# A change to a kernel

A Trainium2 kernel in raw Bass for eight cores. Each change is traced through the code before it is run; then its result is given, and at the end why.

## The inputs

From the reference program:

~~~python
kernel_name = 'mk_hybrid_d1_jaxref_1024_9b812c'
~~~

The reference program's inputs, by name, type and shape, before any split over the cores:

~~~text
L0_attn_a_x: float32 [8, 4096, 1024]
L0_attn_a_Wq: float32 [1024, 1024]
L0_attn_a_bq: float32 [1024]
L0_attn_a_Wk: float32 [1024, 1024]
L0_attn_a_bk: float32 [1024]
L0_attn_a_Wv: float32 [1024, 1024]
L0_attn_a_bv: float32 [1024]
L0_attn_a_Wo: float32 [1024, 1024]
L0_attn_a_bo: float32 [1024]
L0_attn_b_Wq: float32 [1024, 1024]
L0_attn_b_Wk: float32 [1024, 192]
L0_attn_b_Wv: float32 [1024, 192]
L0_attn_b_key_decoder: float32 [32, 16, 3, 2]
L0_attn_b_value_decoder: float32 [16, 192, 64]
L0_attn_b_Wproj: float32 [1024, 1024]
L0_ffn_w1: float32 [1024, 4096]
L0_ffn_b1: float32 [4096]
L0_ffn_w2: float32 [4096, 1024]
L0_ffn_b2: float32 [1024]
~~~

## The kernel

This version passes the check below. Parts that the changes do not touch are left out, as marked.

~~~python
import numpy as np
import ml_dtypes
from contextlib import ExitStack
import concourse.bass as bass
import concourse.mybir as mybir
from concourse.bass_utils import run_bass_kernel_spmd
F32 = mybir.dt.float32
BF16 = mybir.dt.bfloat16
AF = mybir.ActivationFunctionType
ALU = mybir.AluOpType
BFNP = ml_dtypes.bfloat16
D = 1024
S = 4096
NT = 8
NC = 8
H = 16
HD = 64
# ... lines 18 to 20 left out
NJ = 32
EPS = 1e-5
class Kern:
    def __init__(self, nc, stack):
# ... lines 25 to 28 left out
        self.wloads = [0] * 33
        E = stack.enter_context
        self.xT = nc.dram_tensor("xT", [D, S], F32, kind="ExternalInput")
        self.outT = nc.dram_tensor("outT", [D, S], F32, kind="ExternalOutput")
# ... lines 33 to 39 stand in the diff
        di = {}
# ... lines 41 to 47 stand in the diff
        ]:
            di[name] = nc.dram_tensor(name, shape, F32, kind="ExternalInput")
        for name, shape in [("COSR", [128, S]), ("SINR", [128, S]),
                            ("SEL2", [2, 128]), ("TRIM", [128, 128])]:
            di[name] = nc.dram_tensor(name, shape, BF16, kind="ExternalInput")
        self.di = di
        self.xnt = [E(nc.sbuf_tensor(f"xnt{t}", [128, S], BF16)) for t in range(NT)]
# ... lines 55 to 67 stand in the diff
        return self.sems[name]
    def wsem(self, i):
        return self.sem(f"w_loaded{i}")
def feat(dram, c0, width=512):
    return dram[:, c0:c0 + width].rearrange("(t p) s -> p t s", p=128)
def chunked(buf, width=512):
    return buf[:, :].rearrange("p (t s) -> p t s", s=width)
def stage_end(k):
    k.stage += 1
    done = k.sem("stage_done")
    nc = k.nc
    nc.tensor.drain().then_inc(done, 1)
    nc.scalar.drain().then_inc(done, 1)
    nc.vector.drain().then_inc(done, 1)
    nc.gpsimd.drain().then_inc(done, 1)
    nc.sync.drain().then_inc(done, 1)
    nc.tensor.wait_ge(done, 5 * k.stage)
    nc.scalar.wait_ge(done, 5 * k.stage)
    nc.vector.wait_ge(done, 5 * k.stage)
    nc.gpsimd.wait_ge(done, 5 * k.stage)
    nc.sync.wait_ge(done, 5 * k.stage)
def const_sp(k):
    q = k.nc.sync
# ... lines 91 to 104 stand in the diff
    t = k.nc.tensor
    r_mean, r_var, r_rstd = rows
    t.wait_ge(k.sem("ln_cast"), i + 1)
    for f in range(NT):
        t.matmul(pst[0:1, :], k.ones_c16[:, :], xb[:, f * 512:(f + 1) * 512],
                 start=(f == 0), stop=(f == NT - 1))
    t.wait_ge(k.sem("ln_square"), i + 1)
    for f in range(NT):
        ins = t.matmul(pst[32:33, :], k.ones_c16[:, :], xsq[:, f * 512:(f + 1) * 512],
                       start=(f == 0), stop=(f == NT - 1))
    ins.then_inc(k.sem("ln_sums"), 1)
    t.wait_ge(k.sem("ln_rows"), i + 1)
    t.matmul(pbm[:, :], k.ones_rf[:, :], r_mean[:, :], start=True, stop=True)
    t.wait_ge(k.sem("ln_rstd"), i + 1)
    t.matmul(pbr[:, :], k.ones_rf[:, :], r_rstd[:, :],
             start=True, stop=True).then_inc(k.sem("ln_bcast"), 1)
def ln_act(k, i, src, xsq, rows):
    a = k.nc.scalar
    r_mean, r_var, r_rstd = rows
    a.activation(xsq[:, :], src[:, :], AF.Square).then_inc(k.sem("ln_square"), 1)
    a.wait_ge(k.sem("ln_rows"), i + 1)
    a.activation(r_rstd[:, :], r_var[:, :], AF.Ln)
    a.drain()
    a.activation(r_rstd[:, :], r_rstd[:, :], AF.Exp, scale=-0.5).then_inc(k.sem("ln_rstd"), 1)
def ln_dve(k, i, src, xb, pst, pbm, pbr, rows, c0):
    v = k.nc.vector
    r_mean, r_var, r_rstd = rows
    v.drain()
    v.tensor_copy(xb[:, :], src[:, :]).then_inc(k.sem("ln_cast"), 1)
    v.wait_ge(k.sem("ln_sums"), i + 1)
    v.tensor_single_scalar(r_mean[:, :], pst[0:1, :], 1.0 / D, ALU.mult)
    v.tensor_scalar(r_var[:, :], pst[32:33, :], 1.0 / D, EPS, op0=ALU.mult, op1=ALU.add)
    v.drain()
    v.tensor_tensor(r_rstd[:, :], r_mean[:, :], r_mean[:, :], ALU.mult)
    v.drain()
    v.tensor_tensor(r_var[:, :], r_var[:, :], r_rstd[:, :],
                    ALU.subtract).then_inc(k.sem("ln_rows"), 1)
    v.wait_ge(k.sem("ln_bcast"), i + 1)
    for f in range(NT):
        fs = slice(f * 512, (f + 1) * 512)
        v.tensor_tensor(xb[:, fs], src[:, fs], pbm[:, :], ALU.subtract)
    v.drain()
    for f in range(NT):
        ins = v.tensor_tensor(k.xnt[f][:, c0:c0 + 512], xb[:, f * 512:(f + 1) * 512],
                              pbr[:, :], ALU.mult)
    ins.then_inc(k.sem("ln_done"), 1)
def ln0_sp(k, m):
    q = k.nc.sync
    for ch in range(8):
        b = ch % 2
        if ch >= 2:
            q.wait_ge(k.sem("ln_done"), ch - 1)
        q.dma_start(chunked(m["xf"][b]), feat(k.xT, ch * 512)).then_inc(k.sem(f"x_in{b}"), 16)
def ln0_pe(k, m):
    k.nc.tensor.wait_ge(k.sem("ones_set"), 1)
    for ch in range(8):
# ... lines 161 to 163 left out
    for ch in range(8):
# ... lines 165 to 168 left out
    for ch in range(8):
# ... lines 170 to 173 left out
def ln0(k):
    nc = k.nc
    with ExitStack() as p:
        E = p.enter_context
        m = {
            "xf": [E(nc.sbuf_tensor(f"p0_xf{i}", [128, NT * 512], F32)) for i in range(2)],
            "xb": [E(nc.sbuf_tensor(f"p0_xb{i}", [128, NT * 512], BF16)) for i in range(2)],
            "xsq": [E(nc.sbuf_tensor(f"p0_xsq{i}", [128, NT * 512], BF16)) for i in range(2)],
            "rows": [(E(nc.sbuf_tensor(f"p0_rm{i}", [1, 512], F32)),
                      E(nc.sbuf_tensor(f"p0_rv{i}", [1, 512], F32)),
                      E(nc.sbuf_tensor(f"p0_rs{i}", [1, 512], F32))) for i in range(2)],
            "pst": [E(nc.psum_tensor(f"p0_pstats{i}", [33, 512], F32)) for i in range(2)],
            "pbm": [E(nc.psum_tensor(f"p0_pbm{i}", [128, 512], F32)) for i in range(2)],
# ... lines 187 to 193 stand in the diff
        ln0_act(k, m)
        ln0_dve(k, m)
    stage_end(k)
# ... lines 197 to 208 stand in the diff
        for tt in range(NT):
            sl = slice((ch * 8 + tt) * 128, (ch * 8 + tt) * 128 + 128)
            for half in range(2):
                n = (ch * 8 + tt) * 2 + half
                hs = slice(half * 512, half * 512 + 512)
                if n >= 2:
                    t.wait_ge(k.sem("k_acted"), n - 1)
                for kt in range(NT):
                    if n == 0:
                        t.wait_ge(k.wsem(kt), k.wloads[kt])
                    t.matmul(m["ppk"][half][:, :], k.xnt[kt][:, sl], m["wka"][kt][:, hs],
                             start=(kt == 0), stop=False)
                if n == 0:
                    t.wait_ge(k.wsem(16), k.wloads[16])
# ... lines 223 to 226 left out
                for kt in range(NT):
                    if n == 0:
                        t.wait_ge(k.wsem(8 + kt), k.wloads[8 + kt])
                    t.matmul(m["ppv"][half][:, :], k.xnt[kt][:, sl], m["wva"][kt][:, hs],
                             start=(kt == 0), stop=False)
                if n == 0:
                    t.wait_ge(k.wsem(17), k.wloads[17])
# ... lines 234 to 237 left out
        for dt in range(NT):
            for eh in range(2):
# ... lines 240 to 242 left out
                for tt in range(NT):
                    ins = t.matmul(m["pkv"][eh][:, :],
# ... lines 245 to 247 left out
                ins.then_inc(k.sem("pkv_full"), 1)
        for tt in range(NT):
            for eh in range(2):
                ins = t.matmul(m["pks"][eh][:, :], k.ones_c16[:, :],
# ... lines 252 to 260 left out
def kv_dve(k, m):
    v = k.nc.vector
    for ch in range(4):
        if ch > 0:
            v.wait_ge(k.sem("kbuf_used"), ch)
        for tt in range(NT):
            for half in range(2):
                n = (ch * 8 + tt) * 2 + half
                hs = slice(half * 512, half * 512 + 512)
# ... lines 270 to 281 left out
        for dt in range(NT):
            for eh in range(2):
# ... lines 284 to 289 left out
                else:
                    if dt == 0 and eh == 0:
                        v.drain()
                    v.tensor_tensor(m["KV32"][dt][:, es], m["KV32"][dt][:, es],
                                    m["pkv"][eh][:, :], ALU.add).then_inc(k.sem("kv_added"), 1)
    v.wait_ge(k.sem("kbuf_used"), 4)
    v.drain()
    v.tensor_single_scalar(m["r_ks"][:, 0:512], m["pks"][0][:, :], 1e-6, ALU.add)
    v.tensor_single_scalar(m["r_ks"][:, 512:1024], m["pks"][1][:, :], 1e-6, ALU.add)
    v.drain()
# ... lines 300 to 313 left out
def kv(k, m):
    nc = k.nc
    with ExitStack() as pa:
        E = pa.enter_context
# ... lines 318 to 327 left out
        m["ppk"] = [E(nc.psum_tensor(f"ppk{i}", [128, 512], F32)) for i in range(2)]
        m["ppv"] = [E(nc.psum_tensor(f"ppv{i}", [128, 512], F32)) for i in range(2)]
        m["pkv"] = [E(nc.psum_tensor(f"pkv{i}", [128, 512], F32)) for i in range(2)]
        m["pks"] = [E(nc.psum_tensor(f"pks{i}", [1, 512], F32)) for i in range(2)]
        kv_pool(k, m)
        kv_pe(k, m)
        kv_act(k, m)
        kv_dve(k, m)
# ... lines 336 to 341 stand in the diff
    for t in range(NT):
        load_w(k, 8 + t, m["woa"][t][:, :], k.di["WoaT"][t * 128:(t + 1) * 128, :])
def ctx_sp(k, m):
    q = k.nc.sync
    for ch in range(8):
        if ch > 0:
            q.wait_ge(k.sem("x1_summed"), ch)
        q.dma_start(chunked(m["xf"]), feat(k.xT, ch * 512)).then_inc(k.sem("res_in"), 16)
        q.wait_ge(k.sem("x1_summed"), ch + 1)
        q.dma_start(feat(k.scr1, ch * 512), chunked(m["x1f"])).then_inc(k.sem("res_out"), 16)
# ... lines 352 to 357 stand in the diff
            n = ch * NT + ot
            os_ = slice(ot * 128, ot * 128 + 128)
            if n >= 2:
                t.wait_ge(k.sem("q_acted"), n - 1)
            for kt in range(NT):
                if n == 0:
                    t.wait_ge(k.wsem(kt), k.wloads[kt])
                t.matmul(m["ppa"][ot % 2][:, :], m["wqa"][kt][:, os_], k.xnt[kt][:, cols],
# ... lines 366 to 372 stand in the diff
            ins = t.matmul(m["pst"][0:1, :], m["ksumT"][:, dt:dt + 1], m["qch"][dt][:, :],
                           start=(dt == 0), stop=(dt == NT - 1))
        ins.then_inc(k.sem("z_full"), 1)
        for et in range(NT):
# ... lines 377 to 379 left out
            for dt in range(NT):
                ins = t.matmul(m["ppb"][et % 2][:, :],
                               m["KV16"][dt][:, et * 128:et * 128 + 128], m["qch"][dt][:, :],
                               start=(dt == 0), stop=(dt == NT - 1))
# ... lines 384 to 390 stand in the diff
            os_ = slice(ot * 128, ot * 128 + 128)
            if ot >= 2:
                t.wait_ge(k.sem("o_scaled"), n - 1)
            elif ch > 0:
                t.wait_ge(k.sem("ln_done"), 8 + ch)
            for et in range(NT):
                if n == 0:
# ... lines 398 to 407 stand in the diff
        for ot in range(NT):
            n = ch * NT + ot
            a.wait_ge(k.sem("q_min"), n + 1)
# ... lines 411 to 420 stand in the diff
            tm = m["tm"][n % 2]
            v.wait_ge(k.sem("ppa_full"), n + 1)
            v.drain()
            v.tensor_single_scalar(tm[:, :], m["ppa"][ot % 2][:, :], 0.0,
                                   ALU.min).then_inc(k.sem("q_min"), 1)
            v.wait_ge(k.sem("q_exp"), n + 1)
            v.scalar_tensor_tensor(m["qch"][ot][:, :], m["ppa"][ot % 2][:, :], 0.0, tm[:, :],
                                   op0=ALU.max, op1=ALU.add).then_inc(k.sem("q_acted"), 1)
        v.wait_ge(k.sem("z_full"), ch + 1)
        v.tensor_copy(r_z[:, :], m["pst"][0:1, :])
        v.drain()
        v.reciprocal(r_rz[:, :], r_z[:, :])
        v.tensor_copy(m["r_z16"][:, :], r_z[:, :]).then_inc(k.sem("z_recip"), 1)
# ... lines 434 to 438 left out
        v.tensor_copy(m["zbs"][:, :], m["pzb"][:, :])
        if ch > 0:
            v.wait_ge(k.sem("res_out"), 16 * ch)
        v.drain()
        for ot in range(NT):
            osl = slice(ot * 512, ot * 512 + 512)
            v.wait_ge(k.sem("ppt_full"), ch * NT + ot + 1)
            v.tensor_tensor(m["x1f"][:, osl], m["ppt"][ot % 2][:, :], m["zbs"][:, :],
                            ALU.mult).then_inc(k.sem("o_scaled"), 1)
        v.wait_ge(k.sem("res_in"), 16 * (ch + 1))
# ... lines 449 to 455 stand in the diff
    with ExitStack() as pb:
        E = pb.enter_context
        m["wqa"] = [E(nc.sbuf_tensor(f"wqa{t}", [128, D], BF16)) for t in range(NT)]
        m["wqa_b"] = E(nc.sbuf_tensor("wqa_b", [1, D], BF16))
        m["woa"] = [E(nc.sbuf_tensor(f"woa{t}", [128, D], BF16)) for t in range(NT)]
        m["qch"] = [E(nc.sbuf_tensor(f"qch{t}", [128, 512], BF16)) for t in range(NT)]
        m["cch"] = [E(nc.sbuf_tensor(f"cch{t}", [128, 512], BF16)) for t in range(NT)]
        m["xf"] = E(nc.sbuf_tensor("p1_xf", [128, NT * 512], F32))
        m["x1f"] = E(nc.sbuf_tensor("p1_x1f", [128, NT * 512], F32))
        m["xb"] = E(nc.sbuf_tensor("p1_xb", [128, NT * 512], BF16))
# ... lines 466 to 471 stand in the diff
        m["ppt"] = [E(nc.psum_tensor(f"ppt{i}", [128, 512], F32)) for i in range(2)]
        m["pzb"] = E(nc.psum_tensor("pzb", [128, 512], F32))
        m["pst"] = E(nc.psum_tensor("p1_pstats", [33, 512], F32))
# ... lines 475 to 479 left out
    stage_end(k)
def linear_attention(k):
    nc = k.nc
    with ExitStack() as outer:
        E = outer.enter_context
        m = {
            "KV16": [E(nc.sbuf_tensor(f"KV16_{t}", [128, D], BF16)) for t in range(NT)],
            "ksumT": E(nc.sbuf_tensor("ksumT", [128, NT], BF16)),
# ... lines 488 to 637 stand in the diff
    for t in range(NT):
        load_w(k, t, m["wkb"][t][:, :], k.di["Wkb"][t * 128:(t + 1) * 128, :])
        load_w(k, 8 + t, m["wvb"][t][:, :], k.di["Wvb"][t * 128:(t + 1) * 128, :])
    for t in range(NT):
        load_w(k, 16 + t, m["wqp"][t][:, :], k.di["Wqb_perm"][t * 128:(t + 1) * 128, :])
    g.dma_start(m["vdec0"][:, :], k.di["Vdec"][0:128, :]).then_inc(k.sem("dec_in"), 16)
    g.dma_start(m["vdec1"][:, :], k.di["Vdec"][128:192, :]).then_inc(k.sem("dec_in"), 16)
    g.dma_start(m["kp0"][:, :], k.di["KDpos"][0:128, :]).then_inc(k.sem("dec_in"), 16)
    g.dma_start(m["kp1"][:, :], k.di["KDpos"][128:192, :]).then_inc(k.sem("dec_in"), 16)
    g.dma_start(m["kn0"][:, :], k.di["KDneg"][0:128, :]).then_inc(k.sem("dec_in"), 16)
    g.dma_start(m["kn1"][:, :], k.di["KDneg"][128:192, :]).then_inc(k.sem("dec_in"), 16)
def zq_sp(k, m):
    q = k.nc.sync
    q.dma_start(m["cosr"][:, :], k.di["COSR"][:, :]).then_inc(k.sem("rope_in"), 16)
    q.dma_start(m["sinr"][:, :], k.di["SINR"][:, :]).then_inc(k.sem("rope_in"), 16)
    q.wait_ge(k.sem("rope_in"), 32)
def zq_pe(k, m):
    t = k.nc.tensor
    p8 = m["p8"]
    for ch in range(8):
        cols = slice(ch * 512, ch * 512 + 512)
        if ch > 0:
            t.wait_ge(k.sem("q_copied"), ch)
        for kt in range(NT):
            if ch == 0:
                t.wait_ge(k.wsem(kt), k.wloads[kt])
            t.matmul(p8[0][:, :], m["wkb"][kt][:, 0:128], k.xnt[kt][:, cols],
                     start=(kt == 0), stop=(kt == NT - 1))
        for kt in range(NT):
            t.matmul(p8[1][0:64, :], m["wkb"][kt][:, 128:192], k.xnt[kt][:, cols],
                     start=(kt == 0), stop=(kt == NT - 1))
        for kt in range(NT):
            if ch == 0:
                t.wait_ge(k.wsem(8 + kt), k.wloads[8 + kt])
            t.matmul(p8[2][:, :], m["wvb"][kt][:, 0:128], k.xnt[kt][:, cols],
                     start=(kt == 0), stop=(kt == NT - 1))
        for kt in range(NT):
            ins = t.matmul(p8[3][0:64, :], m["wvb"][kt][:, 128:192], k.xnt[kt][:, cols],
                           start=(kt == 0), stop=(kt == NT - 1))
        ins.then_inc(k.sem("z_full_b"), 1)
        t.wait_ge(k.sem("z_copied"), ch + 1)
        for ot in range(NT):
            for kt in range(NT):
                if ch == 0 and ot == 0:
                    t.wait_ge(k.wsem(16 + kt), k.wloads[16 + kt])
                ins = t.matmul(p8[ot][:, :], m["wqp"][kt][:, ot * 128:ot * 128 + 128],
                               k.xnt[kt][:, cols], start=(kt == 0), stop=(kt == NT - 1))
        ins.then_inc(k.sem("q_full"), 1)
def zq_dve(k, m):
    v = k.nc.vector
    p8 = m["p8"]
    for ch in range(8):
        cols = slice(ch * 512, ch * 512 + 512)
# ... lines 691 to 696 left out
        for ot in range(NT):
# ... lines 698 to 702 left out
def zq(k, m):
    nc = k.nc
    with ExitStack() as bb:
        E = bb.enter_context
# ... lines 707 to 711 left out
        m["wvb"] = [E(nc.sbuf_tensor(f"wvb{t}", [128, VR], BF16)) for t in range(NT)]
        m["wqp"] = [E(nc.sbuf_tensor(f"wqp{t}", [128, D], BF16)) for t in range(NT)]
        m["p8"] = [E(nc.psum_tensor(f"p8_{i}", [128, 512], F32)) for i in range(8)]
# ... lines 715 to 728 left out
def attn_pe(k, m):
    t_ = k.nc.tensor
    psc, expb, vpair, kpair = m["psc"], m["expb"], m["vpair"], m["kpair"]
    def values(g):
# ... lines 733 to 736 left out
        c0 = first_col(c, t)
# ... lines 738 to 749 left out
    for p in range(8):
# ... lines 751 to 753 left out
        for ch in range(8):
            cols = slice(ch * 512, ch * 512 + 512)
# ... lines 756 to 776 left out
        for i, (c, t) in enumerate(TILES):
            g = p * NTL + i
            b = g % 2
            c0 = first_col(c, t)
            tsl = slice(t * 128, t * 128 + 128)
            if i >= 2:
                t_.wait_ge(k.sem("e_done"), g - 1)
            t_.matmul(psc[b][:, c0:512], kpair[0:64, tsl],
                      k.xnt[p][0:64, c * 512 + c0:(c + 1) * 512],
                      start=True, stop=True, tile_position=(0, 0))
            t_.matmul(psc[b][:, 512 + c0:1024], kpair[64:128, tsl],
                      k.xnt[p][64:128, c * 512 + c0:(c + 1) * 512],
                      start=True, stop=True, tile_position=(64, 0)).then_inc(k.sem("s_full"), 1)
            if i > 0:
                values(g - 1)
        values(p * NTL + NTL - 1)
# ... lines 793 to 799 stand in the diff
        r = m["rd"][tail % 2]
        a.wait_ge(k.sem("y_added"), p * NTL + 2 * (c + 1) * (c + 2))
        if tail >= 2:
            a.wait_ge(k.sem(f"rd_out{tail % 2}"), 32 * (tail // 2))
        a.activation(ln0[:, :], py0[64:65, :], AF.Ln)
        a.activation(ln1[:, :], py1[64:65, :], AF.Ln)
        a.drain()
        a.activation(r[:, 0:512], ln0[:, :], AF.Exp, scale=-1.0)
        a.activation(r[:, 512:1024], ln1[:, :], AF.Exp,
                     scale=-1.0).then_inc(k.sem("y_recip"), 1)
    for p in range(8):
        for i, (c, t) in enumerate(TILES):
            g = p * NTL + i
            b = g % 2
            c0 = first_col(c, t)
# ... lines 815 to 817 left out
            if not masked(c, t):
                a.activation(expb[b][:, :], psc[b][:, :], AF.Exp,
                             scale=0.125).then_inc(k.sem("e_done"), 1)
            else:
                a.activation(expb[b][:, c0:512], psc[b][:, c0:512], AF.Exp, scale=0.125)
                a.activation(expb[b][:, 512 + c0:1024], psc[b][:, 512 + c0:1024], AF.Exp,
                             scale=0.125).then_inc(k.sem("e_done"), 1)
# ... lines 825 to 832 left out
def attn_dve(k, m):
# ... lines 834 to 836 left out
    def rope_q(p):
        x = k.xnt[p]
        v.drain()
        swap_halves(v, m["qB"], x)
        v.drain()
# ... lines 842 to 858 left out
    for p in range(8):
# ... lines 860 to 863 left out
        for ch in range(8):
            cols = slice(ch * 512, ch * 512 + 512)
# ... lines 866 to 874 left out
        v.tensor_tensor(m["kpair"][:, :], m["kpair"][:, :], m["kB"][:, :],
                        ALU.add).then_inc(k.sem("k_roped"), 1)
# ... lines 877 to 881 left out
        for i, (c, t) in enumerate(TILES):
            g = p * NTL + i
            b = g % 2
            c0 = first_col(c, t)
            if masked(c, t):
# ... lines 887 to 889 left out
                v.tensor_tensor(expb[b][:, 512 + c0:512 + c0 + 128],
                                expb[b][:, 512 + c0:512 + c0 + 128], trim[:, :],
                                ALU.mult).then_inc(k.sem("mask_done"), 1)
# ... lines 893 to 895 left out
def attn_sp(k, m):
    q = k.nc.sync
    q.dma_start(m["trim"][:, :], k.di["TRIM"][:, :]).then_inc(k.sem("trim_in"), 16)
# ... lines 899 to 913 left out
    q.wait_ge(k.sem("rd_out0"), 32 * 32)
    q.wait_ge(k.sem("rd_out1"), 32 * 32)
def attn(k, m):
# ... lines 917 to 922 stand in the diff
        m["qB"] = E(nc.sbuf_tensor("qropeB", [128, S], BF16))
        m["vpair"] = E(nc.sbuf_tensor("vpair", [128, 32 * 130], BF16))
        m["expb"] = [E(nc.sbuf_tensor(f"expb{i}", [128, 1024], BF16)) for i in range(2)]
        m["ybuf"] = [E(nc.sbuf_tensor(f"ybuf{i}", [64, 512], BF16)) for i in range(2)]
        m["rd"] = [E(nc.sbuf_tensor(f"r_d01_{i}", [1, 1024], BF16)) for i in range(2)]
        m["kpair"] = E(nc.sbuf_tensor("kpair", [128, S], BF16))
        m["trim"] = E(nc.sbuf_tensor("trim", [128, 128], BF16))
        m["psc"] = [E(nc.psum_tensor(f"psc{i}", [128, 1024], F32)) for i in range(2)]
        m["pys"] = [[E(nc.psum_tensor(f"py{s_}{h_}", [65, 512], F32)) for h_ in range(2)]
# ... lines 932 to 940 left out
def proj_sp(k, m):
    q = k.nc.sync
    q.dma_start(m["sel2"][:, :], k.di["SEL2"][:, :]).then_inc(k.sem("sel_in"), 16)
    def load_y(ch):
        b = ch % 2
        cols = slice(ch * 512, ch * 512 + 512)
        if ch >= 2:
            q.wait_ge(k.sem("p_full"), NT * (ch - 1))
        q.dma_start(chunked(m["ybT"][b]), feat(k.yscr, ch * 512)).then_inc(k.sem(f"yb_in{b}"), 16)
# ... lines 950 to 953 left out
    for ch in range(8):
# ... lines 955 to 958 left out
        q.dma_start(chunked(m["xf"]), feat(k.scr2, ch * 512)).then_inc(k.sem("p_res_in"), 16)
        q.wait_ge(k.sem("x3_summed"), NT * (ch + 1))
        q.dma_start(feat(k.scr3, ch * 512), chunked(m["x3f"])).then_inc(k.sem("x3_out"), 16)
    q.wait_ge(k.sem("x3_out"), 16 * 8)
def proj_pe(k, m):
# ... lines 964 to 969 left out
        for kt in range(NT):
# ... lines 971 to 976 left out
    bcast(0)
    for ch in range(8):
        if ch + 1 < 8:
# ... lines 980 to 986 stand in the diff
            for kt in range(NT):
                if ch == 0 and ot == 0:
                    t.wait_ge(k.wsem(kt), k.wloads[kt])
                ins = t.matmul(m["pr"][ot % 2][:, :], m["wpr"][kt][:, ot * 128:ot * 128 + 128],
# ... lines 991 to 1001 stand in the diff
        b = ch % 2
        v.wait_ge(k.sem(f"yb_in{b}"), 32 * (ch // 2 + 1))
        for kt in range(NT):
            ks = slice(kt * 512, kt * 512 + 512)
            v.wait_ge(k.sem("bc_full"), ch * NT + kt + 1)
            v.tensor_tensor(m["ybT"][b][:, ks], m["ybT"][b][:, ks], m["pbc"][kt % 2][:, :],
                            ALU.mult).then_inc(k.sem("y_normed"), 1)
    normalise(0)
    for ch in range(8):
# ... lines 1011 to 1014 left out
            v.wait_ge(k.sem("x3_out"), 16 * ch)
        for ot in range(NT):
            osl = slice(ot * 512, ot * 512 + 512)
# ... lines 1018 to 1024 stand in the diff
    with ExitStack() as p3:
# ... lines 1026 to 1031 stand in the diff
            "xf": E(nc.sbuf_tensor("p3_xf", [128, NT * 512], F32)),
            "x3f": E(nc.sbuf_tensor("p3_x3f", [128, NT * 512], F32)),
            "xb": E(nc.sbuf_tensor("p3_xb", [128, NT * 512], BF16)),
            "xsq": E(nc.sbuf_tensor("p3_xsq", [128, NT * 512], BF16)),
            "pr": [E(nc.psum_tensor(f"pr{i}", [128, 512], F32)) for i in range(2)],
            "pb": [E(nc.psum_tensor(f"pb{i}", [128, 512], F32)) for i in range(2)],
            "pbc": [E(nc.psum_tensor(f"pbc{i}", [128, 512], F32)) for i in range(2)],
            "pst": E(nc.psum_tensor("pst3", [33, 512], F32)),
# ... lines 1040 to 1046 left out
def softmax_attention(k):
    nc = k.nc
    with ExitStack() as outer:
        E = outer.enter_context
        m = {
# ... lines 1052 to 1056 left out
            "sinr": E(nc.sbuf_tensor("sinr", [128, S], BF16)),
# ... lines 1058 to 1065 left out
def build_program():
    nc = bass.Bass("TRN2", target_bir_lowering=False)
    with ExitStack() as stack:
# ... lines 1069 to 1079 stand in the diff
    x = g("L0_attn_a_x")
    xT = np.ascontiguousarray(x.transpose(0, 2, 1))
    shared = {}
    shared["WqaT"] = np.ascontiguousarray(
        np.concatenate([g("L0_attn_a_Wq").T, g("L0_attn_a_bq")[None, :]], axis=0))
    shared["WkaT"] = np.ascontiguousarray(
        np.concatenate([g("L0_attn_a_Wk").T, g("L0_attn_a_bk")[None, :]], axis=0))
    shared["WvaT"] = np.ascontiguousarray(
# ... lines 1088 to 1096 stand in the diff
        base = (h // 2) * 128 + (h % 2) * 64
        for j in range(FF):
            perm[base + j] = h * HD + 2 * j
            perm[base + 32 + j] = h * HD + 2 * j + 1
    shared["Wqb_perm"] = np.ascontiguousarray(g("L0_attn_b_Wq")[:, perm])
    shared["Wkb"] = g("L0_attn_b_Wk")
    shared["Wvb"] = g("L0_attn_b_Wv")
    kd = g("L0_attn_b_key_decoder")
    br_, bi_ = kd[..., 0], kd[..., 1]
    KDpos = np.zeros((VR, D), np.float32)
    KDneg = np.zeros((VR, D), np.float32)
# ... lines 1108 to 1121 left out
    half = HD // 2
# ... lines 1123 to 1138 left out
def kernel(**inputs):
    xT, shared = _host_prep(inputs)
# ... lines 1141 to 1145 left out
~~~

## The check

Each version is built for the chip and then run in the instruction-level simulator with its race detector on. The run must end, and the outputs must be finite and agree with the reference within bounds. A version can fail by a data race, a semaphore race, a deadlock, NaN or inf, wrong values, a read of memory that it has not written, or a refusal by the build. The simulator fills memory that was never written with NaN and refuses most reads of bytes that still belong to an earlier tile. The race detector takes semaphore waits and drains, with what follows from them, as order. Queue order serves between TensorE's matmuls and transposes, except in the row-tile case below; on another engine it does not order a compute instruction's write after an earlier compute instruction's read, whatever the distance. It also counts as data races, when nothing orders them, two engines on one PSUM bank and 32-partition quadrant, reads included; two matmuls from different row tiles of one tiling mode into one bank and quadrant; and two Pool instructions in which different Q7 cores both read or both write the same 16 partitions, the cores being counted from each operand's start partition. A wait on an engine's compute instruction covers its earlier compute instructions. Most reads of SBUF or PSUM bytes last written under another tensor's name are refused, padding included.

## Change 1, to the kernel above

~~~diff
--- before.py
+++ after.py
@@ -33,7 +33,8 @@
         self.scr1 = nc.dram_tensor("scr1", [D, S], F32, kind="Internal")
         self.scr2 = nc.dram_tensor("scr2", [D, S], F32, kind="Internal")
         self.scr3 = nc.dram_tensor("scr3", [D, S], F32, kind="Internal")
-        self.scr_h = nc.dram_tensor("scr_h", [4096, S], BF16, kind="Internal")
+        self.w1b = nc.dram_tensor("w1b", [128, 32 * D], BF16, kind="Internal")
+        self.w2b = nc.dram_tensor("w2b", [128, 32 * D], BF16, kind="Internal")
         self.yscr = nc.dram_tensor("yscr", [D, S], BF16, kind="Internal")
         self.drec = nc.dram_tensor("drec", [H, S], BF16, kind="Internal")
         self.d_ksum = nc.dram_tensor("d_ksum", [D], BF16, kind="Internal")
@@ -41,7 +42,7 @@
         for name, shape in [
             ("WqaT", [D + 1, D]), ("WkaT", [D + 1, D]),
             ("WvaT", [D + 1, D]), ("WoaT", [D, D]), ("boa", [1, D]),
-            ("w1", [D, 4096]), ("b1c", [128, NJ]), ("w2", [4096, D]),
+            ("w1p", [128, 32 * D]), ("b1c", [128, NJ]), ("w2p", [128, 32 * D]),
             ("b2c", [128, NT]), ("Wqb_perm", [D, D]), ("Wkb", [D, VR]),
             ("Wvb", [D, VR]), ("KDpos", [VR, D]), ("KDneg", [VR, D]),
             ("Vdec", [VR, D]), ("Wproj", [D, D]),
@@ -55,13 +56,12 @@
         self.ones_r16 = E(nc.sbuf_tensor("ones_r16", [1, 128], BF16))
         self.ones_c16 = E(nc.sbuf_tensor("ones_c16", [128, 1], BF16))
         self.ones_rf = E(nc.sbuf_tensor("ones_rf", [1, 128], F32))
-        self.ones512 = E(nc.sbuf_tensor("ones512", [1, 512], BF16))
         self.b1_s = E(nc.sbuf_tensor("b1_s", [128, NJ], F32))
         self.b2_s = E(nc.sbuf_tensor("b2_s", [128, NT], F32))
-        self.boa16 = E(nc.sbuf_tensor("s_boa16", [1, D], BF16))
-        self.rows = (E(nc.sbuf_tensor("r_mean", [1, 512], F32)),
-                     E(nc.sbuf_tensor("r_var", [1, 512], F32)),
-                     E(nc.sbuf_tensor("r_rstd", [1, 512], F32)))
+        self.mean_w = E(nc.sbuf_tensor("mean_w", [128, 128], BF16))
+    def row_tiles(self, E, tag):
+        return tuple(E(self.nc.sbuf_tensor(f"{tag}_{n}", [1, 512], F32))
+                     for n in ("mean", "var", "rstd"))
     def sem(self, name):
         if name not in self.sems:
             self.sems[name] = self.stack.enter_context(self.nc.semaphore(name))
@@ -91,14 +91,10 @@
     q.dma_start(k.b1_s[:, :], k.di["b1c"][:, :]).then_inc(k.sem("const_in"), 16)
     q.dma_start(k.b2_s[:, :], k.di["b2c"][:, :]).then_inc(k.sem("const_in"), 16)
     q.wait_ge(k.sem("const_in"), 32)
-def const_pool(k):
-    g = k.nc.gpsimd
-    g.dma_start(k.boa16[:, :], k.di["boa"][:, :]).then_inc(k.sem("boa_in"), 16)
-    g.wait_ge(k.sem("boa_in"), 16)
 def const_dve(k):
     v = k.nc.vector
     v.memset(k.ones_r16[:, :], 1.0)
-    v.memset(k.ones512[:, :], 1.0)
+    v.memset(k.mean_w[:, :], 1.0 / D)
     v.memset(k.ones_c16[:, :], 1.0)
     v.memset(k.ones_rf[:, :], 1.0).then_inc(k.sem("ones_set"), 1)
 def ln_pe(k, i, xb, xsq, pst, pbm, pbr, rows):
@@ -187,7 +183,6 @@
             "pbr": [E(nc.psum_tensor(f"p0_pbr{i}", [128, 512], F32)) for i in range(2)],
         }
         const_sp(k)
-        const_pool(k)
         const_dve(k)
         ln0_sp(k, m)
         ln0_pe(k, m)
@@ -197,12 +192,21 @@
 def load_w(k, i, dst, src):
     k.nc.gpsimd.dma_start(dst, src).then_inc(k.wsem(i), 16)
     k.wloads[i] += 16
+def cast_pool(k):
+    g = k.nc.gpsimd
+    for b in range(8):
+        bs = slice(b * 4096, b * 4096 + 4096)
+        g.dma_start(k.w1b[:, bs], k.di["w1p"][:, bs]).then_inc(k.sem("ffw_cast"), 16)
+    for b in range(8):
+        bs = slice(b * 4096, b * 4096 + 4096)
+        g.dma_start(k.w2b[:, bs], k.di["w2p"][:, bs]).then_inc(k.sem("ffw_cast"), 16)
 def kv_pool(k, m):
     for t in range(NT):
         load_w(k, t, m["wka"][t][:, :], k.di["WkaT"][t * 128:(t + 1) * 128, :])
         load_w(k, 8 + t, m["wva"][t][:, :], k.di["WvaT"][t * 128:(t + 1) * 128, :])
     load_w(k, 16, m["wka_b"][:, :], k.di["WkaT"][D:D + 1, :])
     load_w(k, 17, m["wva_b"][:, :], k.di["WvaT"][D:D + 1, :])
+    cast_pool(k)
 def kv_pe(k, m):
     t = k.nc.tensor
     for ch in range(4):
@@ -336,6 +340,8 @@
         kv_sp(k, m)
     stage_end(k)
 def ctx_pool(k, m):
+    k.nc.gpsimd.memset(m["ones512"][:, :], 1.0).then_inc(k.sem("ones512_set"), 1)
+    k.nc.gpsimd.dma_start(m["boa16"][:, :], k.di["boa"][:, :]).then_inc(k.sem("boa_in"), 16)
     for t in range(NT):
         load_w(k, t, m["wqa"][t][:, :], k.di["WqaT"][t * 128:(t + 1) * 128, :])
     load_w(k, 16, m["wqa_b"][:, :], k.di["WqaT"][D:D + 1, :])
@@ -352,6 +358,8 @@
     q.wait_ge(k.sem("res_out"), 16 * 8)
 def ctx_pe(k, m):
     t = k.nc.tensor
+    t.wait_ge(k.sem("ones512_set"), 1)
+    t.wait_ge(k.sem("boa_in"), 16)
     for ch in range(8):
         cols = slice(ch * 512, ch * 512 + 512)
         for ot in range(NT):
@@ -366,7 +374,7 @@
                          start=(kt == 0), stop=False)
             if n == 0:
                 t.wait_ge(k.wsem(16), k.wloads[16])
-            t.matmul(m["ppa"][ot % 2][:, :], m["wqa_b"][:, os_], k.ones512[:, :],
+            t.matmul(m["ppa"][ot % 2][:, :], m["wqa_b"][:, os_], m["ones512"][:, :],
                      start=False, stop=True).then_inc(k.sem("ppa_full"), 1)
         t.wait_ge(k.sem("q_acted"), NT * (ch + 1))
         for dt in range(NT):
@@ -384,7 +392,7 @@
             ins.then_inc(k.sem("ppb_full"), 1)
         t.wait_ge(k.sem("c_copied"), NT * (ch + 1))
         t.wait_ge(k.sem("z_recip"), ch + 1)
-        t.matmul(m["pzb"][:, :], k.ones_rf[:, :], k.rows[1][:, :],
+        t.matmul(m["pzb"][:, :], k.ones_rf[:, :], m["rows"][1][:, :],
                  start=True, stop=True).then_inc(k.sem("zb_full"), 1)
         for ot in range(NT):
             n = ch * NT + ot
@@ -398,10 +406,10 @@
                     t.wait_ge(k.wsem(8 + et), k.wloads[8 + et])
                 t.matmul(m["ppt"][ot % 2][:, :], m["woa"][et][:, os_], m["cch"][et][:, :],
                          start=(et == 0), stop=False)
-            t.matmul(m["ppt"][ot % 2][:, :], k.boa16[:, os_], m["r_z16"][:, :],
+            t.matmul(m["ppt"][ot % 2][:, :], m["boa16"][:, os_], m["r_z16"][:, :],
                      start=False, stop=True).then_inc(k.sem("ppt_full"), 1)
         t.wait_ge(k.sem("o_scaled"), NT * (ch + 1))
-        ln_pe(k, 8 + ch, m["xb"], m["xsq"], m["pst"], m["ppt"][0], m["ppt"][1], k.rows)
+        ln_pe(k, 8 + ch, m["xb"], m["xsq"], m["pst"], m["ppt"][0], m["ppt"][1], m["rows"])
 def ctx_act(k, m):
     a = k.nc.scalar
     for ch in range(8):
@@ -411,10 +419,10 @@
             a.activation(m["tm"][n % 2][:, :], m["tm"][n % 2][:, :],
                          AF.Exp).then_inc(k.sem("q_exp"), 1)
         a.wait_ge(k.sem("x1_summed"), ch + 1)
-        ln_act(k, 8 + ch, m["x1f"], m["xsq"], k.rows)
+        ln_act(k, 8 + ch, m["x1f"], m["xsq"], m["rows"])
 def ctx_dve(k, m):
     v = k.nc.vector
-    r_z, r_rz, _ = k.rows
+    r_z, r_rz, _ = m["rows"]
     for ch in range(8):
         for ot in range(NT):
             n = ch * NT + ot
@@ -449,7 +457,7 @@
         v.drain()
         v.tensor_tensor(m["x1f"][:, :], m["x1f"][:, :], m["xf"][:, :],
                         ALU.add).then_inc(k.sem("x1_summed"), 1)
-        ln_dve(k, 8 + ch, m["x1f"], m["xb"], m["pst"], m["ppt"][0], m["ppt"][1], k.rows,
+        ln_dve(k, 8 + ch, m["x1f"], m["xb"], m["pst"], m["ppt"][0], m["ppt"][1], m["rows"],
                ch * 512)
 def ctx(k, m):
     nc = k.nc
@@ -466,6 +474,9 @@
         m["xsq"] = E(nc.sbuf_tensor("p1_xsq", [128, NT * 512], BF16))
         m["tm"] = [E(nc.sbuf_tensor(f"tm1_{i}", [128, 512], F32)) for i in range(2)]
         m["zbs"] = E(nc.sbuf_tensor("zbs", [128, 512], F32))
+        m["ones512"] = E(nc.sbuf_tensor("ones512", [1, 512], BF16))
+        m["boa16"] = E(nc.sbuf_tensor("s_boa16", [1, D], BF16))
+        m["rows"] = k.row_tiles(E, "p1")
         m["r_z16"] = E(nc.sbuf_tensor("r_z16", [1, 512], BF16))
         m["ppa"] = [E(nc.psum_tensor(f"ppa{i}", [128, 512], F32)) for i in range(2)]
         m["ppb"] = [E(nc.psum_tensor(f"ppb{i}", [128, 512], F32)) for i in range(2)]
@@ -488,150 +499,192 @@
         }
         kv(k, m)
         ctx(k, m)
-def up_pool(k, m):
-    for t in range(NT):
-        load_w(k, t, m["w1s"][t][:, :], k.di["w1"][t * 128:(t + 1) * 128, :])
-def up_pe(k, m, r):
+NB = 4
+HALF = 512
+def ff_sp(k, m, r):
+    q = k.nc.sync
+    if r == 0:
+        q.wait_ge(k.sem("ffw_cast"), 16 * 16)
+    for n in range(64):
+        b = n % 16
+        src = k.w1b if b < 8 else k.w2b
+        if n >= NB:
+            C, o = divmod(n - NB, 16)
+            if o < 8:
+                q.wait_ge(k.sem("pph_full"), ((r * 4 + C) * 8 + o + 1) * 8)
+            else:
+                q.wait_ge(k.sem("py_full"), ((r * 4 + C) * 8 + o - 7) * 2)
+        q.dma_start(m["ring"][n % NB][:, :],
+                    src[:, (b % 8) * 4096:(b % 8) * 4096 + 4096]
+                    ).then_inc(k.sem(f"blk_in{n % NB}"), 16)
+    for i in range(NB):
+        q.wait_ge(k.sem(f"blk_in{i}"), 16 * (r + 1) * 64 // NB)
+def ff_pool(k, m, r, src, dst):
+    g = k.nc.gpsimd
+    for C in range(4):
+        n = r * 4 + C
+        if C > 0:
+            g.wait_ge(k.sem("ff_out"), 16 * n)
+            if r == 0:
+                g.wait_ge(k.sem("fln_done"), 2 * C)
+        g.dma_start(chunked(m["xf"], 1024), feat(src, C * 1024, 1024)).then_inc(k.sem("ff_res_in"), 16)
+        g.wait_ge(k.sem("y_summed"), 16 * (n + 1))
+        g.dma_start(feat(dst, C * 1024, 1024), chunked(m["xf"], 1024)).then_inc(k.sem("ff_out"), 16)
+    g.wait_ge(k.sem("ff_out"), 16 * 4 * (r + 1))
+def ff_pe(k, m, r):
     t = k.nc.tensor
-    for ch in range(8):
-        cols = slice(ch * 512, ch * 512 + 512)
+    pph, pyo, ring, h = m["pph"], m["pyo"], m["ring"], m["h"]
+    def ln_sums(i):
+        c0 = i * HALF
+        t.wait_ge(k.sem("fln_cast"), i + 1)
+        if i > 0:
+            t.wait_ge(k.sem("fln_var"), i)
+        for f in range(NT):
+            t.matmul(m["pmean"][:, :], k.mean_w[:, :], k.xnt[f][:, c0:c0 + HALF],
+                     start=(f == 0), stop=(f == NT - 1))
+        t.wait_ge(k.sem("fln_square"), i + 1)
+        for f in range(NT):
+            ins = t.matmul(m["psq"][:, :], k.mean_w[:, :], m["xsq"][:, f * HALF:(f + 1) * HALF],
+                           start=(f == 0), stop=(f == NT - 1))
+        ins.then_inc(k.sem("fln_sums"), 1)
+    for C in range(4):
         for jt in range(NJ):
-            n = (r * 8 + ch) * NJ + jt
-            if ch * NJ + jt >= 2:
-                t.wait_ge(k.sem("h_acted"), n - 1)
-            for kt in range(NT):
-                if ch == 0 and jt == 0:
-                    t.wait_ge(k.wsem(kt), k.wloads[kt])
-                ins = t.matmul(m["pph"][jt % 2][:, :], m["w1s"][kt][:, jt * 128:jt * 128 + 128],
-                               k.xnt[kt][:, cols], start=(kt == 0), stop=(kt == NT - 1))
-            ins.then_inc(k.sem("pph_full"), 1)
-def up_act(k, m, r):
+            n = r * 64 + C * 16 + jt // 4
+            if jt % 4 == 0:
+                t.wait_ge(k.sem(f"blk_in{n % NB}"), 16 * (n // NB + 1))
+            w = ring[n % NB]
+            for half in range(2):
+                u = ((r * 4 + C) * NJ + jt) * 2 + half
+                c0 = C * 1024 + half * HALF
+                if u >= 3:
+                    t.wait_ge(k.sem("h_acted"), u - 2)
+                for kt in range(NT):
+                    ws = (jt % 4) * D + kt * 128
+                    ins = t.matmul(pph[u % 3][:, :], w[:, ws:ws + 128],
+                                   k.xnt[kt][:, c0:c0 + HALF],
+                                   start=(kt == 0), stop=(kt == NT - 1))
+                ins.then_inc(k.sem("pph_full"), 1)
+            if r == 0 and C > 0 and jt in (7, 15):
+                ln_sums((C - 1) * 2 + jt // 8)
+        t.wait_ge(k.sem("h_acted"), (r * 4 + C + 1) * NJ * 2)
+        for ot in range(NT):
+            n = r * 64 + C * 16 + 8 + ot
+            t.wait_ge(k.sem(f"blk_in{n % NB}"), 16 * (n // NB + 1))
+            w = ring[n % NB]
+            for half in range(2):
+                u = ((r * 4 + C) * NT + ot) * 2 + half
+                if u >= 2:
+                    t.wait_ge(k.sem("y_summed"), u - 1)
+                for jt in range(NJ):
+                    hs = jt * 1024 + half * HALF
+                    ins = t.matmul(pyo[half][:, :], w[:, jt * 128:jt * 128 + 128],
+                                   h[:, hs:hs + HALF], start=(jt == 0), stop=(jt == NJ - 1))
+                ins.then_inc(k.sem("py_full"), 1)
+    if r == 0:
+        ln_sums(6)
+        ln_sums(7)
+def ff_act(k, m, r):
     a = k.nc.scalar
-    for ch in range(8):
+    def ln_square(i):
+        xs = chunked(m["xf"], 1024)[:, :, (i % 2) * HALF:(i % 2) * HALF + HALF]
+        a.wait_ge(k.sem("y_summed"), (i // 2 * NT + NT) * 2)
+        if i > 0:
+            a.wait_ge(k.sem("fln_sums"), i)
+        a.activation(chunked(m["xsq"]), xs, AF.Square).then_inc(k.sem("fln_square"), 1)
+    def ln_rstd(i):
+        a.wait_ge(k.sem("fln_var"), i + 1)
+        a.activation(m["var"][:, :], m["var"][:, :], AF.Ln)
+        a.drain()
+        a.activation(m["rstd"][:, :], m["var"][:, :], AF.Exp,
+                     scale=-0.5).then_inc(k.sem("fln_rstd"), 1)
+    for C in range(4):
         for jt in range(NJ):
-            n = (r * 8 + ch) * NJ + jt
-            b = jt % 2
-            a.wait_ge(k.sem("pph_full"), n + 1)
-            if n >= 2:
-                a.wait_ge(k.sem(f"h_out{b}"), 16 * (n // 2))
-            a.activation(m["hs"][b][:, :], m["pph"][b][:, :], AF.Gelu,
-                         bias=k.b1_s[:, jt:jt + 1]).then_inc(k.sem("h_acted"), 1)
-def up_sp(k, m, r):
-    q = k.nc.sync
-    for ch in range(8):
-        cols = slice(ch * 512, ch * 512 + 512)
-        for jt in range(NJ):
-            n = (r * 8 + ch) * NJ + jt
-            b = jt % 2
-            q.wait_ge(k.sem("h_acted"), n + 1)
-            q.dma_start(k.scr_h[jt * 128:jt * 128 + 128, cols],
-                        m["hs"][b][:, :]).then_inc(k.sem(f"h_out{b}"), 16)
-    q.wait_ge(k.sem("h_out0"), 16 * (r + 1) * 128)
-    q.wait_ge(k.sem("h_out1"), 16 * (r + 1) * 128)
-def ff_up(k, r):
+            if r == 0 and C > 0 and jt == 2:
+                ln_square((C - 1) * 2)
+            if r == 0 and C > 0 and jt == 10:
+                ln_rstd((C - 1) * 2)
+                ln_square((C - 1) * 2 + 1)
+            if r == 0 and C > 0 and jt == 18:
+                ln_rstd((C - 1) * 2 + 1)
+            for half in range(2):
+                u = ((r * 4 + C) * NJ + jt) * 2 + half
+                hs = jt * 1024 + half * HALF
+                a.wait_ge(k.sem("pph_full"), u + 1)
+                a.activation(m["h"][:, hs:hs + HALF], m["pph"][u % 3][:, :], AF.Gelu,
+                             bias=k.b1_s[:, jt:jt + 1]).then_inc(k.sem("h_acted"), 1)
+    if r == 0:
+        for i in (6, 7):
+            ln_square(i)
+            ln_rstd(i)
+def ff_dve(k, m, r):
+    v = k.nc.vector
+    def ln_cast(i):
+        c0 = i * HALF
+        hs = (i % 2) * HALF
+        for f in range(NT):
+            ins = v.tensor_copy(k.xnt[f][:, c0:c0 + HALF],
+                                m["xf"][:, f * 1024 + hs:f * 1024 + hs + HALF])
+        ins.then_inc(k.sem("fln_cast"), 1)
+    def ln_norm(i):
+        c0 = i * HALF
+        hs = (i % 2) * HALF
+        v.wait_ge(k.sem("fln_sums"), i + 1)
+        v.tensor_copy(m["mean"][:, :], m["pmean"][:, :])
+        v.drain()
+        v.tensor_tensor(m["rstd"][:, :], m["mean"][:, :], m["mean"][:, :], ALU.mult)
+        v.drain()
+        v.scalar_tensor_tensor(m["var"][:, :], m["psq"][:, :], EPS, m["rstd"][:, :],
+                               op0=ALU.add, op1=ALU.subtract).then_inc(k.sem("fln_var"), 1)
+        for f in range(NT):
+            v.tensor_tensor(k.xnt[f][:, c0:c0 + HALF],
+                            m["xf"][:, f * 1024 + hs:f * 1024 + hs + HALF], m["mean"][:, :],
+                            ALU.subtract)
+        v.wait_ge(k.sem("fln_rstd"), i + 1)
+        v.drain()
+        for f in range(NT):
+            ins = v.tensor_tensor(k.xnt[f][:, c0:c0 + HALF], k.xnt[f][:, c0:c0 + HALF],
+                                  m["rstd"][:, :], ALU.mult)
+        ins.then_inc(k.sem("fln_done"), 1)
+    for C in range(4):
+        for ot in range(NT):
+            for half in range(2):
+                u = ((r * 4 + C) * NT + ot) * 2 + half
+                xs = slice(ot * 1024 + half * HALF, ot * 1024 + half * HALF + HALF)
+                if ot == 0 and half == 0:
+                    v.wait_ge(k.sem("ff_res_in"), 16 * (r * 4 + C + 1))
+                v.wait_ge(k.sem("py_full"), u + 1)
+                v.scalar_tensor_tensor(m["xf"][:, xs], m["pyo"][half][:, :],
+                                       k.b2_s[:, ot:ot + 1], m["xf"][:, xs], op0=ALU.add,
+                                       op1=ALU.add).then_inc(k.sem("y_summed"), 1)
+        if r == 0:
+            v.drain()
+            ln_cast(C * 2)
+            ln_cast(C * 2 + 1)
+            ln_norm(C * 2)
+            ln_norm(C * 2 + 1)
+def ff(k, r, src, dst):
     nc = k.nc
     with ExitStack() as p:
         E = p.enter_context
         m = {
-            "w1s": [E(nc.sbuf_tensor(f"f{r}w1_{t}", [128, 4096], BF16)) for t in range(NT)],
-            "hs": [E(nc.sbuf_tensor(f"f{r}hs{i}", [128, 512], BF16)) for i in range(2)],
-            "pph": [E(nc.psum_tensor(f"f{r}pph{i}", [128, 512], F32)) for i in range(2)],
+            "ring": [E(nc.sbuf_tensor(f"f{r}ring{i}", [128, 4096], BF16)) for i in range(NB)],
+            "h": E(nc.sbuf_tensor(f"f{r}h", [128, NJ * 1024], BF16)),
+            "xf": E(nc.sbuf_tensor(f"f{r}xf", [128, NT * 1024], F32)),
+            "pph": [E(nc.psum_tensor(f"f{r}pph{i}", [128, 512], F32)) for i in range(3)],
+            "pyo": [E(nc.psum_tensor(f"f{r}pyo{i}", [128, 512], F32)) for i in range(2)],
         }
-        up_pool(k, m)
-        up_pe(k, m, r)
-        up_act(k, m, r)
-        up_sp(k, m, r)
-    stage_end(k)
-OTS = (3, 4, 5, 6, 7, 0, 1, 2)
-def down_pool(k, m):
-    for j in range(NJ):
-        load_w(k, j, m["w2s"][j][:, :], k.di["w2"][j * 128:(j + 1) * 128, :])
-def down_sp(k, m, r, src, dst):
-    q = k.nc.sync
-    for ch in range(8):
-        cols = slice(ch * 512, ch * 512 + 512)
-        n = r * 8 + ch
-        for g in range(8):
-            G = n * 8 + g
-            if ch * 8 + g >= 4:
-                q.wait_ge(k.sem("hb_used"), G - 3)
-            q.dma_start(chunked(m["hb"][g % 4]),
-                        k.scr_h[g * 512:(g + 1) * 512, cols].rearrange("(t p) s -> p t s", p=128)
-                        ).then_inc(k.sem(f"hb_in{g % 4}"), 16)
-            if g == 0:
-                if ch > 0:
-                    q.wait_ge(k.sem("y_summed"), n)
-                q.dma_start(chunked(m["xf"]), feat(src, ch * 512)).then_inc(k.sem("ff_res_in"), 16)
-            if g == 3 and ch > 0:
-                q.wait_ge(k.sem("y_summed"), n)
-                q.dma_start(feat(dst, (ch - 1) * 512),
-                            chunked(m["x2f"])).then_inc(k.sem("ff_out"), 16)
-    q.wait_ge(k.sem("y_summed"), r * 8 + 8)
-    q.dma_start(feat(dst, 7 * 512), chunked(m["x2f"])).then_inc(k.sem("ff_out"), 16)
-    q.wait_ge(k.sem("ff_out"), 16 * 8 * (r + 1))
-def down_pe(k, m, r):
-    t = k.nc.tensor
-    for ch in range(8):
-        n = r * 8 + ch
-        for g in range(8):
-            G = n * 8 + g
-            t.wait_ge(k.sem(f"hb_in{g % 4}"), 16 * (G // 4 + 1))
-            for ot in OTS:
-                if g == 0 and ch > 0:
-                    if r == 0 and ot < 3:
-                        t.wait_ge(k.sem("ln_done"), 16 + ch)
-                    else:
-                        t.wait_ge(k.sem("y_summed"), n)
-                for jj in range(4):
-                    jt = g * 4 + jj
-                    if ch == 0 and ot == OTS[0]:
-                        t.wait_ge(k.wsem(jt), k.wloads[jt])
-                    ins = t.matmul(m["pyo"][ot][:, :], m["w2s"][jt][:, ot * 128:ot * 128 + 128],
-                                   m["hb"][g % 4][:, jj * 512:jj * 512 + 512],
-                                   start=(jt == 0), stop=(jt == NJ - 1))
-            ins.then_inc(k.sem("hb_used"), 1)
         if r == 0:
-            ln_pe(k, 16 + ch, m["xb"], m["xsq"], m["pyo"][0], m["pyo"][1], m["pyo"][2], k.rows)
-def down_act(k, m, r):
-    if r == 0:
-        for ch in range(8):
-            k.nc.scalar.wait_ge(k.sem("y_summed"), ch + 1)
-            ln_act(k, 16 + ch, m["x2f"], m["xsq"], k.rows)
-def down_dve(k, m, r):
-    v = k.nc.vector
-    for ch in range(8):
-        n = r * 8 + ch
-        v.wait_ge(k.sem("hb_used"), 8 * (n + 1))
-        v.wait_ge(k.sem("ff_res_in"), 16 * (n + 1))
-        if n > 0:
-            v.wait_ge(k.sem("ff_out"), 16 * n)
-        for ot in range(NT):
-            osl = slice(ot * 512, ot * 512 + 512)
-            ins = v.scalar_tensor_tensor(m["x2f"][:, osl], m["pyo"][ot][:, :],
-                                         k.b2_s[:, ot:ot + 1], m["xf"][:, osl],
-                                         op0=ALU.add, op1=ALU.add)
-        ins.then_inc(k.sem("y_summed"), 1)
-        if r == 0:
-            ln_dve(k, 16 + ch, m["x2f"], m["xb"], m["pyo"][0], m["pyo"][1], m["pyo"][2],
-                   k.rows, ch * 512)
-def ff_down(k, r, src, dst):
-    nc = k.nc
-    with ExitStack() as p:
-        E = p.enter_context
-        m = {
-            "w2s": [E(nc.sbuf_tensor(f"f{r}w2_{j}", [128, D], BF16)) for j in range(NJ)],
-            "hb": [E(nc.sbuf_tensor(f"f{r}hb{i}", [128, 4 * 512], BF16)) for i in range(4)],
-            "xf": E(nc.sbuf_tensor(f"f{r}xf", [128, NT * 512], F32)),
-            "x2f": E(nc.sbuf_tensor(f"f{r}x2f", [128, NT * 512], F32)),
-            "xb": E(nc.sbuf_tensor(f"f{r}xb", [128, NT * 512], BF16)),
-            "xsq": E(nc.sbuf_tensor(f"f{r}xsq", [128, NT * 512], BF16)),
-            "pyo": [E(nc.psum_tensor(f"f{r}pyo{o}", [128, 512], F32)) for o in range(NT)],
-        }
-        down_pool(k, m)
-        down_sp(k, m, r, src, dst)
-        down_pe(k, m, r)
-        down_act(k, m, r)
-        down_dve(k, m, r)
+            m["xsq"] = E(nc.sbuf_tensor("fxsq", [128, NT * HALF], BF16))
+            m["mean"] = E(nc.sbuf_tensor("fmean", [128, HALF], F32))
+            m["var"] = E(nc.sbuf_tensor("fvar", [128, HALF], F32))
+            m["rstd"] = E(nc.sbuf_tensor("frstd", [128, HALF], F32))
+            m["pmean"] = E(nc.psum_tensor("fpmean", [128, 512], F32))
+            m["psq"] = E(nc.psum_tensor("fpsq", [128, 512], F32))
+        ff_sp(k, m, r)
+        ff_pool(k, m, r, src, dst)
+        ff_pe(k, m, r)
+        ff_act(k, m, r)
+        ff_dve(k, m, r)
     stage_end(k)
 def zq_pool(k, m):
     g = k.nc.gpsimd
@@ -793,7 +846,7 @@
 def attn_act(k, m):
     a = k.nc.scalar
     psc, expb = m["psc"], m["expb"]
-    ln0, ln1 = k.rows[1], k.rows[2]
+    ln0, ln1 = m["rows"][1], m["rows"][2]
     def recip(tail):
         p, c = divmod(tail, 8)
         py0, py1 = m["pys"][tail % 2]
@@ -917,6 +970,7 @@
     nc = k.nc
     with ExitStack() as rp:
         E = rp.enter_context
+        m["rows"] = k.row_tiles(E, "at")
         m["kpre"] = E(nc.sbuf_tensor("kpre", [128, S], BF16))
         m["kB"] = E(nc.sbuf_tensor("kB", [128, S], BF16))
         m["qA"] = E(nc.sbuf_tensor("qropeA", [128, S], BF16))
@@ -980,7 +1034,7 @@
             bcast(ch + 1)
         t.wait_ge(k.sem("y_normed"), NT * (ch + 1))
         if ch > 0:
-            t.wait_ge(k.sem("ln_done"), 24 + ch)
+            t.wait_ge(k.sem("ln_done"), 16 + ch)
         for ot in range(NT):
             if ot >= 2:
                 t.wait_ge(k.sem("x3_summed"), ch * NT + ot - 1)
@@ -991,11 +1045,11 @@
                                m["ybT"][ch % 2][:, kt * 512:kt * 512 + 512],
                                start=(kt == 0), stop=(kt == NT - 1))
             ins.then_inc(k.sem("p_full"), 1)
-        ln_pe(k, 24 + ch, m["xb"], m["xsq"], m["pst"], m["pb"][0], m["pb"][1], k.rows)
+        ln_pe(k, 16 + ch, m["xb"], m["xsq"], m["pst"], m["pb"][0], m["pb"][1], m["rows"])
 def proj_act(k, m):
     for ch in range(8):
         k.nc.scalar.wait_ge(k.sem("x3_summed"), NT * (ch + 1))
-        ln_act(k, 24 + ch, m["x3f"], m["xsq"], k.rows)
+        ln_act(k, 16 + ch, m["x3f"], m["xsq"], m["rows"])
 def proj_dve(k, m):
     v = k.nc.vector
     def normalise(ch):
@@ -1018,7 +1072,7 @@
             v.wait_ge(k.sem("p_full"), ch * NT + ot + 1)
             v.tensor_tensor(m["x3f"][:, osl], m["pr"][ot % 2][:, :], m["xf"][:, osl],
                             ALU.add).then_inc(k.sem("x3_summed"), 1)
-        ln_dve(k, 24 + ch, m["x3f"], m["xb"], m["pst"], m["pb"][0], m["pb"][1], k.rows,
+        ln_dve(k, 16 + ch, m["x3f"], m["xb"], m["pst"], m["pb"][0], m["pb"][1], m["rows"],
                ch * 512)
 def proj(k):
     nc = k.nc
@@ -1026,6 +1080,7 @@
         E = p3.enter_context
         m = {
             "wpr": [E(nc.sbuf_tensor(f"wpr{t}", [128, D], BF16)) for t in range(NT)],
+            "rows": k.row_tiles(E, "p3"),
             "sel2": E(nc.sbuf_tensor("sel2", [2, 128], BF16)),
             "drecb": [E(nc.sbuf_tensor(f"drecb{i}", [2, 8 * 512], BF16)) for i in range(2)],
             "ybT": [E(nc.sbuf_tensor(f"ybT{i}", [128, 8 * 512], BF16)) for i in range(2)],
@@ -1069,11 +1124,9 @@
         k = Kern(nc, stack)
         ln0(k)
         linear_attention(k)
-        ff_up(k, 0)
-        ff_down(k, 0, k.scr1, k.scr2)
+        ff(k, 0, k.scr1, k.scr2)
         softmax_attention(k)
-        ff_up(k, 1)
-        ff_down(k, 1, k.scr3, k.outT)
+        ff(k, 1, k.scr3, k.outT)
     return nc
 def _host_prep(inputs):
     g = lambda n: np.ascontiguousarray(np.asarray(inputs[n], dtype=np.float32))
@@ -1088,9 +1141,11 @@
         np.concatenate([g("L0_attn_a_Wv").T, g("L0_attn_a_bv")[None, :]], axis=0))
     shared["WoaT"] = np.ascontiguousarray(g("L0_attn_a_Wo").T)
     shared["boa"] = np.ascontiguousarray(g("L0_attn_a_bo")[None, :])
-    shared["w1"] = g("L0_ffn_w1")
+    w1 = g("L0_ffn_w1").reshape(NT, 128, NJ, 128)
+    shared["w1p"] = np.ascontiguousarray(w1.transpose(1, 2, 0, 3)).reshape(128, 32 * D)
     shared["b1c"] = np.ascontiguousarray(g("L0_ffn_b1").reshape(NJ, 128).T)
-    shared["w2"] = g("L0_ffn_w2")
+    w2 = g("L0_ffn_w2").reshape(NJ, 128, NT, 128)
+    shared["w2p"] = np.ascontiguousarray(w2.transpose(1, 2, 0, 3)).reshape(128, 32 * D)
     shared["b2c"] = np.ascontiguousarray(g("L0_ffn_b2").reshape(NT, 128).T)
     perm = np.zeros(D, dtype=np.int64)
     for h in range(H):
~~~

### Trace

1. Hunks in order.
 - DRAM: `scr_h` goes; `w1b` and `w2b` [128, 32768] bf16 come in. Inputs become `w1p`, `w2p`.
 - Globals: `ones512`, `boa16`, `rows` leave; `mean_w` [128,128] arrives; `row_tiles` makes rows per stage.
 - `const_pool` goes, `mean_w` is memset. `cast_pool` issues 16 casting DMAs on `ffw_cast`.
 - ctx: Pool fills `ones512` and `boa16`; rows come from `m`.
 - `ff_up`/`ff_down` become `ff`: a 4-slot ring, `h`, `xf`, three `pph`, two `pyo`, and for r=0 the `fln_*` chain with `pmean`, `psq`.
 - attn and proj take `m["rows"]`; proj's LN index drops from 24 to 16.
 - Host: `w1p`/`w2p` permutations.

2. SBUF in `ff` for r=0, bytes per partition. `xnt` 8×8192 = 65536; ring 4×8192 = 32768; `h` 32×1024×2 = 65536; `xf` 8×1024×4 = 32768; `xsq` 8192; mean, var, rstd 3×2048 = 6144. The sum is 210944. Globals: 256 + 32 (ones_c16 padded) + 512 + 128 + 32 + 256 = 1216. Total 212160 against about 212,800, leaving about 650. It fits on the printed figures; `Kern.__init__` lines 25 to 28 are left out. The Trainium skill's SBUF page gives about 208 KiB after the descriptor scratch. PSUM: 3+2+1+1 = 7 of 8 banks.

3. Weight layout. `w1.reshape(NT,128,NJ,128).transpose(1,2,0,3)` gives column jt*1024 + kt*128 + c. Block b holds jt 4b to 4b+3, and PE reads `(jt % 4) * D + kt * 128`: equal. `w2` gives ot*4096 + jt*128 + c, read as `jt * 128` within block 8+ot. `h` is written and read at jt*1024 + half*512. Values agree.

4. Is `w1b` written before its first read? `q.wait_ge(k.sem("ffw_cast"), 16 * 16)` asks 256, and 16 DMAs give exactly 256, so no partial count can pass. The cast is issued from Pool, as casts must be. Round 1 follows round 0 through stage ends.

5. Ring reuse. n=4: C=0, o=0, wait `pph_full` ≥ 8, which is jt 0..3 by two halves. n=12: o=8, wait `py_full` ≥ 2, one ot. n=20: C=1, o=0, wait (8+1)*8 = 72 = 64+8. Last, n=63: divmod(59,16) = (3,11), py_full ≥ (24+4)*2 = 56 = 48+8. Each releases slot n-4 exactly. PE waits `blk_in` 16*(n//4+1); round 1 starts at n=64 with 17*16, after 16 loads per slot. Only one load per slot is in flight, since the releasing matmuls waited on its predecessor.

6. `pph`: unit u waits `h_acted` ≥ u-2, meaning unit u-3, the same bank, is read. `pyo`: u waits `y_summed` ≥ u-1, meaning u-2. Round 1 starts at u=256 and u=64, matching completed totals. Gelu of the next C overwrites `h`: it waits `pph_full`, posted by a matmul after every down matmul of the previous C, and a wait covers earlier instructions. Down matmuls wait (r*4+C+1)*64 on `h_acted`.

7. Is `xf` reloaded while still in use? Pool waits `ff_out` 16*n for the store and, in r=0, `fln_done` 2*C. `fln_done` is on the last DVE multiply, so earlier DVE reads of `xf` are covered. ACT's Square reads `xf` too: Square posts `fln_square`, PE waits it before `fln_sums`, DVE waits that before `fln_done`. Ordered by chain. The store waits 16*(n+1) on `y_summed`; LN only reads `xf`. In r=1 the store's wait covers all DVE uses.

8. LN chain by hand, C=1. DVE after chunk 0: `v.drain()`, casts 0 and 1 into `xnt`, then waits `fln_sums` 1. ACT at jt=2 waits `y_summed` 16 and squares. PE after jt=7 waits `fln_cast` 1, `fln_square` 1, posts `fln_sums` 1. DVE posts `fln_var` 1, waits `fln_rstd`. ACT at jt=10 does Ln and Exp, then square 1 after `fln_sums` 1. PE reaches jt=15 with ACT free past jt=10, and `ln_sums(1)` waits `fln_var` 1, `fln_square` 2. ACT at jt=18 waits `fln_var` 2. Each dependency lies earlier in the other queue. The tail: ACT `ln_square(6)` needs `fln_sums` 6, done in C=3; PE `ln_sums(7)` needs `fln_var` 7; ACT `ln_rstd(6)` needs the same, then squares 7. No cycle.

9. Does the normalisation overwrite live data? `xnt` columns of chunk C are cast after `py_full`, which follows all up matmuls of that C on PE. PE's up matmuls of C+1 read other columns. The subtract overwrites the cast after `fln_sums`, so PE's reads are over, and drains separate it from the cast's writes. The multiply follows `v.drain()`.

10. Small tiles. `mean` is rewritten in the next `ln_norm`; its last readers, the subtracts, sit before the drain after `fln_rstd`. `rstd` is rewritten by the square of the mean, after a drain that covers the earlier multiplies. `var` is rewritten by DVE after `fln_rstd`, hence after ACT's Exp read. ACT's `a.drain()` separates Ln from Exp, and Exp overwrites `rstd` only after `fln_var`, posted by its reader. `pmean` is refilled after `fln_var` i, posted by DVE after its copy; `psq` is read by that very instruction. `xsq` is rewritten after `fln_sums`. No bank is shared by two engines unguarded.

11. Operands: `scalar_tensor_tensor` takes one PSUM tensor each time, with SBUF as the other, all starting at partition 0. `mean_w` = 1/1024 is exact in bf16; 128 equal columns leave the mean on every partition, so no broadcast is needed. EPS is added to E[x²] before subtracting mean². `chunked(...)` slices give 3-D patterns with partitions in dim 0.

12. ctx: `ones512` and `boa16` are written by Pool and a DMA under their own names; PE waits `ones512_set` 1 and `boa_in` 16 first. `rows[1]` is written by DVE's reciprocal before `z_recip`. In attn, Ln writes `rows` before Exp reads them, and `m["rows"]` is set at the head of `attn`. In proj `ln_dve` and `ln_act` fill them before PE.

13. LN counters: ln0 brings 8 and ctx 8 more, so proj starts at 16; `ln_done` ≥ 16+ch matches the lowered index in PE, ACT and DVE alike. Whether an elided proj line holds an old count is not visible. Weight semaphores rely on `k.wloads`, so dropping the FFN loads shifts both sides.

14. Weighing: no printed line yields a fault. Space is the tightest point, with about 650 bytes spare. The riskiest new access is the `xf` reload under LN readers on two engines, closed by `g.wait_ge(k.sem("fln_done"), 2 * C)` with the square-to-sums chain. The forecast is a pass.

Verdict before the run: it passes the check (chance of passing: 86 in 100).

### Result

The version passed the check. It also gave the right result on a Trainium2 chip.

## Why change 1 passed

A near version failed with a data race:

~~~text
PsumBankConflict: PSUM bank conflict (core 0): DVE READ(fpmean) and the earlier PE WRITE(fpmean) both use PSUM bank 5, partitions 0-31, and nothing orders them: the earlier instruction is PE instruction #7963 and engine DVE is only synchronized with PE instructions through #7960.
Prior Instruction I-11272 :  PE Matmult out=[dt.float32@fpmean_set:[[512, 128], [1, 512]]] in=[dt.bfloat16@xnt2_set+3584:[[4096, 128], [1, 512]], dt.bfloat16@mean_w_set:[[128, 128], [1, 128]]] start_tensor_calc=False stop_tensor_calc=False tile_size=(128, 128) tile_position=(0, 0) 
[cut]
~~~

From that version to this one:

~~~diff
--- before.py
+++ after.py
@@ -538,4 +538,6 @@
         c0 = i * HALF
         t.wait_ge(k.sem("fln_cast"), i + 1)
+        if i > 0:
+            t.wait_ge(k.sem("fln_var"), i)
         for f in range(NT):
             t.matmul(m["pmean"][:, :], k.mean_w[:, :], k.xnt[f][:, c0:c0 + HALF],
~~~

The chain around `pmean` is where this could most easily have broken. `ff_dve` casts both halves of a chunk before it normalises either, so `fln_cast` already admits the next half while DVE still has to copy the last half's sums out of `pmean`. At the tail, where `ln_sums(7)` directly follows `ln_sums(6)`, the only line that holds PE back is `t.wait_ge(k.sem("fln_var"), i)`: `fln_var` is posted by the DVE instruction that reads `psq`, after the copy of `pmean`, and a wait covers an engine's earlier instructions.

The near version lacks that wait. Its PE write reads `xnt2_set+3584`; 3584 = 7 × 512, so it belongs to `ln_sums(7)`, which directly follows `ln_sums(6)`. DVE is synchronised through #7960, likely the last matmul of `ln_sums(6)`, whose `fln_sums` it waited for. #7963 is then the third matmul into `pmean`, f = 2, matching `xnt2`. The conflicting DVE read is the `tensor_copy` of `pmean` in `ln_norm(6)`: that copy is DVE's only read of `pmean`, and `ln_norm(7)` waits for `fln_sums` 8, which is posted after #7963.

The rule, two engines on one bank and quadrant, stands in the message. The Trainium skill's PSUM page gives the same hazard, raised as `PSUM_COLLISION`. The near version on a chip: not run.

The trace in hindsight. The forecast was right. Step 10 decided it: "`pmean` is refilled after `fln_var` i, posted by DVE after its copy" is exactly what the near version lacked.

Recounted: 212160 bytes against about 212,800 leaves about 650; ring waits 8, 2, 72 and 56; round 1 starting at units 256 and 64.

Step 14 ranked the `xf` reload as riskiest, while the near version broke at `pmean`. Step 2 left lines 25 to 28 open, and step 13 left a possible old LN count in elided proj lines; the pass settles both for the simulator, and the correct chip result supports it.

To carry over. When a change lets one PSUM accumulator be refilled per half chunk, check that the refilling engine waits on a count posted after the last read, since a count saying the next input is ready may be met long before.
